# A change to a kernel

A Trainium2 kernel in raw Bass. Each change is traced through the code before it is run; then its result is given, and at the end why.

## The inputs

The reference program's inputs, by name, type and shape:

~~~text
x: float32 [8, 512, 256]
cond_1024: float32 [8, 256]
mask_BxS_bk1: bool [8, 512]
L0_cond_Wq: float32 [256, 256]
L0_cond_bq: float32 [256]
L0_cond_Wk: float32 [256, 256]
L0_cond_bk: float32 [256]
L0_cond_Wv: float32 [256, 256]
L0_cond_bv: float32 [256]
L0_cond_Wo: float32 [256, 256]
L0_cond_bo: float32 [256]
L0_cond_Wln1: float32 [256, 512]
L0_cond_bln1: float32 [512]
L0_cond_Wln2: float32 [256, 512]
L0_cond_bln2: float32 [512]
L0_cond_W1: float32 [256, 1024]
L0_cond_b1: float32 [1024]
L0_cond_W2: float32 [1024, 256]
L0_cond_b2: float32 [256]
L1_cond_W_mod: float32 [256, 1536]
L1_cond_b_mod: float32 [1536]
L1_cond_W_qkv: float32 [256, 3072]
L1_cond_W_out: float32 [1024, 256]
L1_cond_b_out: float32 [256]
L1_cond_W1: float32 [256, 1024]
L1_cond_b1: float32 [1024]
L1_cond_W2: float32 [1024, 256]
L1_cond_b2: float32 [256]
L2_cond_qkv_w: float32 [768, 256]
L2_cond_qkv_b: float32 [768]
L2_cond_proj_w: float32 [256, 256]
L2_cond_proj_b: float32 [256]
L2_cond_fc1_w: float32 [1024, 256]
L2_cond_fc1_b: float32 [1024]
L2_cond_fc2_w: float32 [256, 1024]
L2_cond_fc2_b: float32 [256]
L2_cond_ada_w: float32 [1536, 256]
L2_cond_ada_b: float32 [1536]
L3_cond_norm1_w: float32 [256]
L3_cond_norm1_b: float32 [256]
L3_cond_norm2_w: float32 [256]
L3_cond_norm2_b: float32 [256]
L3_cond_adaln1_W: float32 [256, 768]
L3_cond_adaln1_b: float32 [768]
L3_cond_adaln2_W: float32 [256, 768]
L3_cond_adaln2_b: float32 [768]
L3_cond_in_proj_W: float32 [256, 1024]
L3_cond_conv_w: float32 [512, 1, 4]
L3_cond_conv_b: float32 [512]
L3_cond_x_proj_W: float32 [512, 80]
L3_cond_dt_proj_W: float32 [16, 512]
L3_cond_dt_proj_b: float32 [512]
L3_cond_A_log: float32 [512, 32]
L3_cond_Dp: float32 [512]
L3_cond_out_proj_W: float32 [512, 256]
L3_cond_w1: float32 [256, 384]
L3_cond_w2: float32 [256, 384]
L3_cond_w3: float32 [384, 256]
~~~

## The kernel

This version passes the check below. Parts that the changes do not touch are left out, as marked.

~~~python
import concourse.bass as bass
from concourse import mybir
import math
from contextlib import ExitStack
from dataclasses import dataclass
FP32 = mybir.dt.float32
FP32R = mybir.dt.float32r
BF16 = mybir.dt.bfloat16
U8 = mybir.dt.uint8
ALU = mybir.AluOpType
ACT = mybir.ActivationFunctionType
AX = mybir.AxisListType
P = 128
B, T, D = 8, 512, 256
KEPT = 2
TT = T // P
# ... lines 17 to 30 left out
IC = DI // P
NS = 32
DTR = D // 16
NJ = 2
HB = P // NJ
DTL = NS
TAPS = 4
HID = (int(2 / 3 * 2 * D) + 63) // 64 * 64
HC = HID // P
MOD0, MOD1, MOD2, MOD3 = 0, 4 * DC, 10 * DC, 16 * DC
MODS = 22 * DC
class Semaphores:
# ... lines 43 to 47 left out
        self.each, self.batch = dict(each), 0
# ... lines 49 to 51 left out
    def at(self, name, n):
        lacking = self.lacking.get(name, 0) if self.batch == B - 1 else 0
        return self.of[name], self.batch * self.each.get(name, 0) - lacking + n
BASE, END = 51744, 229344
class Arena:
    def __init__(self, nc, tag, regions):
# ... lines 58 to 60 left out
        self.end = [end for _, end, _ in regions]
    def __call__(self, name, shape, dt):
# ... lines 63 to 66 left out
        assert self.next[n] <= self.end[n], (self.tag, name, self.next[n], self.end[n])
# ... lines 68 to 71 left out
class First:
# ... lines 73 to 77 left out
    scaled: object
# ... lines 79 to 123 left out
class Norm:
    def __init__(self, sb, S, ident, half, eps):
        self.S, self.ident, self.half, self.eps = S, ident, half, eps
# ... lines 127 to 131 left out
    def vector(self, nc, dve, x, n):
        self.stats(nc, dve, x, n)
        self.scaled(nc, dve, x, n)
    def stats(self, nc, dve, x, n):
        S = self.S
# ... lines 137 to 141 left out
    def scaled(self, nc, dve, x, n):
        S = self.S
# ... lines 144 to 149 left out
    def gpsimd(self, nc, pool, n):
        S = self.S
# ... lines 152 to 155 left out
        nc.gpsimd.tensor_tensor(self.rs[:, n, :], self.ve[:, n, :], self.half[:, :], ALU.pow).then_inc(S["rstd"], 1)
    def tensor(self, nc, pe, n, banks):
        S = self.S
# ... lines 159 to 165 left out
        S = self.S
# ... lines 167 to 170 left out
class NormAhead:
# ... lines 172 to 177 left out
    def vector(self, nc, dve, b, n):
        self.stats(nc, dve, b, n)
        self.scaled(nc, dve, b, n)
    def scaled(self, nc, dve, b, n):
        self.norm.scaled(nc, dve, self.of(b), n)
# ... lines 183 to 208 left out
        self.S, self.mod, self.columns = S, mod, columns
# ... lines 210 to 239 left out
def mlp_tensor(nc, pe, S, banks, hT, w1, w2, g, norm, ahead=None):
# ... lines 241 to 267 left out
class Modulation:
    FIRST, REST = range(0, MOD1), range(MOD1, MODS)
    def __init__(self, nc, consts, io, sb, banks):
# ... lines 271 to 280 left out
        sem = nc.alloc_semaphore
# ... lines 282 to 311 left out
    def constants(self, pool):
# ... lines 313 to 318 left out
        nc.gpsimd.memset(self.c["half"][:, :], -0.5).then_inc(s_c, 1)
# ... lines 320 to 372 left out
def narrow_attention_layer(nc, consts, io, tag, mod0, eps, masked, spill, pool_of, regions):
# ... lines 374 to 398 left out
    if True:
        sb = Arena(nc, tag, regions)
# ... lines 401 to 431 left out
        S = Semaphores(pool_of, LN_SEMS + [
            "load", "ones", "ones_in", "late", "cur", "gate_out", "gate_rows", "qk_filled", "v_filled", "qk", "part1", "rest", "part2",
            "part3", "v", "parts_out0", "parts_out1", "parts_out2", "parts_out3", "stacks0", "stacks1", "valid_in",
            "mask_in", "max_filled", "max_taken", "max_high", "max_low", "max_turned", "max_rows", "st_filled",
            "exp", "av", "oT", "turned", "rec", "normed", "oT_norm", "y_filled", "res", "up_filled", "gelu",
            "down_filled", "mlp_out", "mlp_res"], {
# ... lines 438 to 447 left out
        norm = Norm(sb, S, ident, consts["half"], eps)
# ... lines 449 to 658 left out
        first = First(
            S=S, load=load, sync=first_sync, rstd=lambda pool: norm.gpsimd(nc, pool, 0),
            stats=lambda dve: ahead.stats(nc, dve, 0, 0), scaled=lambda dve: ahead.scaled(nc, dve, 0, 0),
# ... lines 662 to 669 left out
        def alone(setup):
            with nc.Block() as block:
# ... lines 672 to 685 left out
                def _(dve):
# ... lines 687 to 691 left out
                    ahead.scaled(nc, dve, 0, 0)
# ... lines 693 to 728 left out
        def mlp_residual(pool, x_b):
            over = lambda row: row.unsqueeze(1).broadcast_to([P, 2, D])
            for k in range(2):
                done = RES_STEPS * k - 2 * RES_STEPS
                half, x_half = tmp[:, k, :, :], x_b[:, 2 * k:2 * k + 2, :]
                pool.wait_ge(*S.at("mlp_out", k - 1))
                nc.gpsimd.tensor_tensor(half, half, over(b2[:, :]), ALU.add).then_inc(S["mlp_res"], 1)
                pool.wait_ge(*S.at("mlp_res", done + 1))
                if gated:
                    nc.gpsimd.tensor_tensor(half, half, over(gates.rows[:, 1, :]), ALU.mult).then_inc(S["mlp_res"], 1)
                    pool.wait_ge(*S.at("mlp_res", done + 2))
                nc.gpsimd.tensor_tensor(x_half, x_half, half, ALU.add).then_inc(S["mlp_res"], 1)
        def sync_batch(sp, b, F):
# ... lines 742 to 748 left out
            for gg in range(1, NG):
                max_rows_in(sp, gg, gg)
                if gated and gg == 1:
# ... lines 752 to 754 left out
                    if spill and b > KEPT:
# ... lines 756 to 780 left out
        def vector_batch(dve, b, F):
# ... lines 782 to 799 left out
            for n in range(LEAD, TILES + GT):
# ... lines 801 to 813 left out
                if F and n == SCALED_AT:
                    F.scaled(dve)
# ... lines 816 to 834 left out
            norm.scaled(nc, dve, x_b, 0)
# ... lines 836 to 1056 left out
def wide_attention_layer(nc, consts, io, tag, mod0, eps, pool_of, regions):
# ... lines 1058 to 1061 left out
    UNITS = PAIRS * TT
# ... lines 1063 to 1073 left out
    if True:
        sb = Arena(nc, tag, regions)
# ... lines 1076 to 1092 left out
        S = Semaphores(pool_of, LN_SEMS + [
            "load", "late", "cur", "gate_out", "gate_rows", "proj_filled", "proj", "st_filled", "neg_max", "exp", "rec",
            "normed", "tr_filled0", "tr_filled1", "probs_T0", "probs_T1", "av", "oT", "y_filled", "res", "up_filled",
            "gelu", "down_filled"], {
            "cur_ahead": 1, "stats": 2 * TT, "aggr": 2 * TT, "var_eps": 2, "rstd": 2, "xn": 2 * TT, "hT_filled": 2 * DC,
            "hT": 2 * DC, "cur": 1, "gate_rows": 16, "proj_filled": PROJ, "proj": PROJ,
# ... lines 1099 to 1101 left out
        norm = Norm(sb, S, ident, consts["half"], eps)
# ... lines 1103 to 1131 left out
        def projected(pair, which, of):
# ... lines 1133 to 1137 left out
            else:
                half = slice(pair % 2 * 2, pair % 2 * 2 + 2)
                nc.scalar.activation(v[:, pair // 2 % 2, half, :].rearrange("p t n -> p (t n)"), of, ACT.Copy)\
# ... lines 1141 to 1193 left out
        first = First(
            S=S, load=load, sync=nothing, rstd=lambda pool: norm.gpsimd(nc, pool, 0),
            stats=lambda dve: ahead.stats(nc, dve, 0, 0), scaled=lambda dve: ahead.scaled(nc, dve, 0, 0),
# ... lines 1197 to 1236 left out
        def vector_batch(dve, b, F):
# ... lines 1238 to 1246 left out
            for u in range(UNITS):
# ... lines 1248 to 1260 left out
                if u == SCALED_AT and more:
                    ahead.scaled(nc, dve, b + 1, 0)
# ... lines 1263 to 1265 left out
                if u == NEXT_SCALED_AT and F:
                    F.scaled(dve)
# ... lines 1268 to 1273 left out
            norm.scaled(nc, dve, x_b, n_mlp)
# ... lines 1275 to 1284 left out
        def scalar_batch(act, b, F):
# ... lines 1286 to 1295 left out
            for u in range(UNITS):
# ... lines 1297 to 1307 left out
                if u in NEXT_AT_UNIT and F:
                    F.modulate(nc, act, NEXT_AT_UNIT.index(u), bank[PROJ_BANK])
                if u in AHEAD_AT_UNIT and more:
                    c = AHEAD_AT_UNIT.index(u)
# ... lines 1312 to 1342 left out
        def tensor_batch(pe, b, F):
# ... lines 1344 to 1386 left out
            def rows_ahead(u):
                if u in NEXT_AT_UNIT and F:
                    c = NEXT_AT_UNIT.index(u)
# ... lines 1390 to 1394 left out
                if u in AHEAD_AT_UNIT and more:
                    c = AHEAD_AT_UNIT.index(u)
# ... lines 1397 to 1511 left out
                @block.tensor
                def _(pe):
                    for b in range(B):
                        S.batch = b
                        tensor_batch(pe, b, F_of(b))
            S.batch = 0
            nc.all_engine_barrier(sems_to_clear=consts["all_sems"])
        return first, body
def mamba_layer(nc, consts, io, tag, mod0, eps, spilled, store, store_half, pool_of, regions):
    ident, ones, mod, x = consts["ident"], consts["ones"], consts["mod"], consts["x"]
    shift1, scale1, gate1, shift2, scale2, gate2 = (k * DC for k in range(6))
    n_mod = 6 * DC
    PAD = TAPS - 1
    GROUPS = NS // NJ
    UNITS = 2 * GROUPS * IC
    OPS = TT * NJ
    DECAYS, HS, HCS, CS = 3, 3, 7, 4
# ... lines 1529 to 1541 stand in the diff
    CUR_AFTER = UNITS // 4
    SKEW = 2
    ROWS = DTL + 2 * NS
    dt_rows = (slice(0, DTL), slice(2 * NS, 2 * NS + DTL))
    c_rows = (slice(DTL, DTL + NS), slice(0, NS))
    b_rows = (slice(DTL + NS, DTL + 2 * NS), slice(NS, 2 * NS))
    x_cols = (slice(0, ROWS), slice(DTL, DTL + ROWS))
    half = lambda k: slice(HB * k, HB * (k + 1))
    def split(i):
        w, g, c = i // (GROUPS * IC), i // IC % GROUPS, i % IC
        return w, g, c
    if True:
        sb = Arena(nc, tag, regions)
        win = sb("win", [P, DC, 2 * DI], FP32)
        xpw = sb("xproj", [P, IC, DTL + ROWS], FP32)
        dtw = sb("dtw", [ROWS, DI], FP32)
        wout = sb("wout", [P, IC, D], FP32)
        w1, w2 = sb("w1", [P, DC, HID], FP32), sb("w2", [P, DC, HID], FP32)
        w3 = sb("w3", [P, HC, D], FP32)
        cw = sb("conv_w", [P, IC, TAPS], FP32)
        cb, dtb, dp = (sb(n, [P, IC], FP32) for n in ("conv_b", "dtb", "dp"))
        a_neg = sb("a_neg", [P, GROUPS, IC, 2], FP32)
# ... lines 1564 to 1569 left out
        dt_rep = sb("dt_rep", [P, 2, IC, 2, T], FP32)
        mid_st, mid_mv = sb("mid_stats", [P, TT, 6], FP32), sb("mid_mean_var", [P, TT, 2], FP32)
        mid_ve, mid_rs, mid_bias = (sb(n, [P, TT], FP32) for n in ("mid_var_eps", "mid_rstd", "mid_bias"))
        S = Semaphores(pool_of, LN_SEMS + [
            "zeroed", "load", "load_a", "a_neg", "gather", "late", "cur", "gate_out", "gate_rows", "pads", "in_filled", "in_taken", "tap0", "taps", "xs",
            "dc_filled", "dc", "bT_filled", "bT", "c_out", "dt_filled", "dt", "y_first", "y_init", "dtx",
            "dtxT_filled", "dtxT_fwd", "dtxT_back", "zero", "c_rep", "dtxB", "dtxB_pool", "dtxB_vec", "decay", "bx_filled", "scan",
            "hc", "hc_last", "norm_bias", "mlp_add", "y_sum", "y_added", "gated", "y_filled", "res", "up_filled", "tanh", "silu", "prod",
            "down_filled"], {
            "cur_ahead": 1, "stats": 2 * TT, "aggr": 2 * TT, "var_eps": 2, "rstd": 2, "xn": 2 * TT, "hT_filled": 2 * DC,
            "hT": 2 * DC, "cur": 1, "gate_rows": 16, "pads": 2, "in_filled": 2 * IC,
            "in_taken": 2 * IC, "tap0": 2 * IC, "taps": 2 * (TAPS - 1) * IC, "xs": 2 * IC, "dc_filled": 2, "dc": 2,
            "bT_filled": 1, "bT": 1, "c_out": 32, "dt_filled": IC, "dt": IC, "y_first": IC, "y_init": IC, "dtx": IC,
            "dtxT_filled": 2 * IC, "dtxT_fwd": IC, "dtxT_back": IC, "dtxB_vec": VEC_OPS, "zero": 1, "c_rep": 16 * NJ * UNITS // IC,
            "dtxB": scaled(UNITS // IC), "dtxB_pool": pool_scaled(UNITS // IC), "decay": 2 * UNITS, "bx_filled": UNITS,
            "scan": UNITS, "hc": UNITS - 1, "hc_last": 1, "norm_bias": 2, "y_sum": UNITS, "y_added": IC, "gated": IC, "y_filled": 2,
            "res": 2 * RES_STEPS + 2, "mlp_add": 2, "up_filled": HC, "tanh": HC, "silu": HC, "prod": HC, "down_filled": 2})
        s_x_in = nc.alloc_semaphore(f"{tag}_x_in")
        s_spill, s_out, x_dram = spilled
# ... lines 1589 to 1594 stand in the diff
        y_psum = psum[:, 4:8, :]
        IN_BANKS = (0, 1, 2, 3)
        DC_BANKS = (6, 7)
        dt_banks = lambda c: psum[:, (0, 2, 4, 0)[c]:(0, 2, 4, 0)[c] + 2, :]
        dtxT_bank = lambda c, w: bank[(2, 4)[c % 2] + w]
        UP_BANKS = ((6, 7), (4, 5), (6, 7))
        bT_psum = psum[:, 6:8, 0:TT * NS]
        c_dram = nc.dram_tensor(f"{tag}_c_dram", (2, NS, T), FP32, kind="Internal").ap()
        norm = Norm(sb, S, ident, consts["half"], eps)
        hT = sb("hT", [P, DC, T], FP32)
        ahead = NormAhead(norm, consts, sb, hT, mod0, n_mod, scale1, shift1)
        dc = sb("dt_and_c", [ROWS, 2, T], FP32)
        gates = Gates(nc, tag, sb, S, mod, [mod0 + gate1, mod0 + gate2])
        tmp = sb("res_tmp", [P, 2, 2, D], FP32)
        x_slot = lambda b: x[:, b % KEPT, :, :]
        hT_mlp = x[:, KEPT + 3, :, :].rearrange("p (c u) d -> p c (u d)", c=DC)
        mlp_tmp = x[:, KEPT + 3, :, :].rearrange("p (k u) d -> p k u d", k=2)
        hid = x[:, KEPT + 4:KEPT + 6, :, :].rearrange("p b t d -> p (b t d)")[:, 0:HC * T].rearrange("p (j t) -> p j t", t=T)
        xp = sb("x_padded", [P, IC, T + 2 * PAD], FP32)
        xs = sb("xs", [P, IC, 2, T], FP32)
        dt_all = sb("dt", [P, IC, 2, T], FP32)
        dtx_B = sb("dtx_B", [P, 2, TT, IC * 2, NJ, HB], FP32)
        decay = sb("decay", [P, DECAYS, 2, T], FP32)
# ... lines 1618 to 1629 stand in the diff
        def load(sp):
            sp.dma_start(win[:, :, :], io[tag + "win"].rearrange("(c p) n -> p c n", p=P)).then_inc(S["load"], 16)
            sp.dma_start(cw[:, :, :], io[tag + "conv_w"].rearrange("(c p) k -> p c k", p=P)).then_inc(S["load"], 16)
            sp.dma_start(cb[:, :], io[tag + "conv_b"]).then_inc(S["load"], 16)
            xpv = io[tag + "xp"].rearrange("(c p) n -> p c n", p=P)
            sp.wait_ge(*S.at("zeroed", 2))
            sp.dma_start(xpw[:, :, c_rows[0]], xpv[:, :, DTR + NS:DTR + 2 * NS]).then_inc(S["load"], 16)
            sp.dma_start(xpw[:, :, b_rows[0]], xpv[:, :, DTR:DTR + NS]).then_inc(S["load"], 16)
            for w, col in ((0, 0), (1, ROWS)):
                sp.dma_start(xpw[:, :, col:col + DTR], xpv[:, :, 0:DTR]).then_inc(S["load"], 16)
                sp.dma_start(dtw[dt_rows[w].start:dt_rows[w].start + DTR, :], io[tag + "dtw"]).then_inc(S["load"], 16)
        LOADS = 9
        def late_sync(sp):
            for to, of in ((wout, "wout"), (w1, "w1"), (w2, "w2"), (w3, "w3")):
                sp.dma_start(to[:, :, :], io[tag + of].rearrange("(c p) n -> p c n", p=P)).then_inc(S["late"], 16)
        def gather_columns(dve):
            for k in range(2):
                nc.vector.tensor_copy(gather[half(k), :], ident[half(k), half(k)]).then_inc(S["gather"], 1)
        def negative_a(act):
            act.wait_ge(*S.at("load_a", 48))
            nc.scalar.activation(a_neg[:, :, :, :], a_neg[:, :, :, :], ACT.Exp).then_inc(S["a_neg"], 1)
            act.wait_ge(*S.at("a_neg", 1))
            nc.scalar.activation(a_neg[:, :, :, :], a_neg[:, :, :, :], ACT.Copy, scale=-1.0).then_inc(S["a_neg"], 1)
            act.wait_ge(*S.at("a_neg", 2))
# ... lines 1654 to 1661 stand in the diff
                                     dtx_T[:, w, t, :].rearrange("p (b d) -> p b d", d=HB), ACT.Copy,
# ... lines 1663 to 1670 stand in the diff
                                        ALU.mult, ALU.mult).then_inc(S["dtxB_pool"], 1)
        def scale_first(dve):
            w, g, _ = split(0)
            for op in range(VEC_OPS):
                t, j = op // NJ, op % NJ
                nc.vector.tensor_scalar(dtx_B[:, 1, t, :, j, :], dtx_T[:, w, t, :].rearrange("p (b d) -> p b d", d=HB),
                                        b_T[:, w, t, NJ * g + j:NJ * g + j + 1], None,
                                        ALU.mult).then_inc(S["dtxB_vec"], 1)
        def decay_unit(i):
            w, g, c = split(i)
            for s in range(2):
                nc.scalar.activation(decay[:, i % DECAYS, s, 1:T], dt_rep[:, w, c, s, 1:T], ACT.Exp,
                                     scale=a_neg[:, g, c, s:s + 1]).then_inc(S["decay"], 1)
        def c_of(i):
            return c_rep[:, i // IC % CS, :].unsqueeze(1).broadcast_to([P, 2, T])
        def fill_bx(i):
            k, c = i // IC, i % IC
            for s in range(2):
                for t in range(TT):
                    last = nc.tensor.transpose(
                        bx_psum(i)[:, s, t * P:(t + 1) * P],
                        dtx_B[:, (k + 1) % 2, t, 2 * c + s, :, :].rearrange("p j d -> p (j d)"), ident[:, :])
            last.then_inc(S["bx_filled"], 1)
        def between_sync(sp):
            sp.wait_ge(*S.at("dc", 2))
            for w in range(2):
                sp.dma_start(c_dram[w], dc[c_rows[w], w, :]).then_inc(S["c_out"], 16)
            for c in range(IC):
# ... lines 1699 to 1706 stand in the diff
            nc.gpsimd.memset(xp[:, :, PAD + T:], 0.0).then_inc(S["pads"], 1)
        rows = lambda k: slice(2 * k, 2 * k + 2)
        cols = lambda k: slice(2 * k * P, (2 * k + 2) * P)
        TAIL_UP = ((2, 3), (6, 7), (4, 5))
        def tail_gpsimd(pool):
            for k in range(2):
                pool.wait_ge(*S.at("aggr", 2 * (k + 1)))
                nc.gpsimd.tensor_scalar(norm.ve[:, 0, rows(k)], norm.mv[:, 0, rows(k), 1], eps, None, ALU.add)\
                    .then_inc(S["var_eps"], 1)
                pool.wait_ge(*S.at("var_eps", k + 1))
                nc.gpsimd.tensor_tensor(norm.rs[:, 0, rows(k)], norm.ve[:, 0, rows(k)], consts["half"][:, rows(k)],
                                        ALU.pow).then_inc(S["rstd"], 1)
        def tail_vector(dve, x_end):
            dve.wait_ge(*S.at("gate_rows", 16))
            for k in range(2):
                dve.wait_ge(*S.at("y_filled", k + 1))
                nc.vector.tensor_tensor(tmp[:, k, :, :], bank[4 + k].rearrange("p (t n) -> p t n", t=2),
# ... lines 1724 to 1739 left out
            for k in range(2):
                for j in range(HC):
                    dve.wait_ge(*S.at("silu", HC * k + j + 1))
# ... lines 1743 to 1745 left out
        def tail_scalar(act):
            act.wait_ge(*S.at("cur", 1))
            act.wait_ge(*S.at("hc", UNITS - 1))
# ... lines 1749 to 1755 left out
            def silu_half(k, j):
                act.wait_ge(*S.at("up_filled", HC * k + j + 1))
# ... lines 1758 to 1764 left out
            for j in range(HC):
                silu_half(1, j)
        def tail_tensor(pe):
# ... lines 1768 to 1791 left out
            for j in range(HC):
                up_half(1, j)
            for k in range(2):
                pe.wait_ge(*S.at("prod", HC * (k + 1)))
                for t in (2 * k, 2 * k + 1):
                    for j in range(HC):
                        last = nc.tensor.matmul(bank[k][:, (t % 2) * D:(t % 2 + 1) * D],
                                                hid[:, j, t * P:(t + 1) * P], w3[:, j, :],
                                                start=(j == 0), stop=(j == HC - 1))
                last.then_inc(S["down_filled"], 1)
        def between_gpsimd(pool, end, begin):
            if not begin:
                tail_gpsimd(pool)
                return
            if begin and end:
                pool.wait_ge(*S.at("scan", UNITS))
                pads(pool)
            if end:
                norm.gpsimd(nc, pool, 1 if begin else 0)
            if begin:
                pool.wait_ge(*S.at("taps", 2 * (TAPS - 1) * IC))
                nc.gpsimd.memset(decay[:, :, :, 0:1], 0.0).then_inc(S["zero"], 1)
                pool.wait_ge(*S.at("bT", 1))
# ... lines 1815 to 1821 stand in the diff
                for j in range(1, TAPS):
                    for w in range(2):
                        if j == 1:
                            dve.wait_ge(*S.at("tap0", 2 * c + w + 1))
                        else:
                            dve.wait_ge(*S.at("taps", 2 * ((TAPS - 1) * c + j - 2) + w + 1))
                        src = xp[:, c, j:j + T] if w == 0 else xp[:, c, T + 2 * PAD - 1 - j:2 * PAD - 1 - j:-1]
                        nc.vector.scalar_tensor_tensor(xs[:, c, w, :], src, cw[:, c, j:j + 1], xs[:, c, w, :],
                                                       ALU.mult, ALU.add).then_inc(S["taps"], 1)
        def between_vector(dve, x_end, nxt, gate):
            end, begin = x_end is not None, nxt < B
            if begin and end:
                gate(0)
                gate(1)
                convolve(dve, range(1))
                gate(2)
                gate(3)
                convolve(dve, range(1, IC))
            elif end:
# ... lines 1841 to 1845 left out
            def dtx(c):
                dve.wait_ge(*S.at("dt", c + 1))
                dve.wait_ge(*S.at("y_init", c + 1))
                nc.vector.tensor_tensor(xs[:, c, :, :], dt_all[:, c, :, :], xs[:, c, :, :], ALU.mult).then_inc(S["dtx"], 1)
# ... lines 1850 to 1858 left out
            if end:
# ... lines 1860 to 1865 left out
            if end:
                norm.scaled(nc, dve, x_end, 1)
            y_init(2)
            y_init(3)
            if end:
                dve.wait_ge(*S.at("cur", 1))
                for c in range(DC):
                    dve.wait_ge(*S.at("hT_filled", DC + c + 1))
                    nc.vector.tensor_scalar(hT_mlp[:, c, :], bank[4 + c], cur[:, scale2 + c:scale2 + c + 1],
                                            cur[:, shift2 + c:shift2 + c + 1], ALU.mult, ALU.add).then_inc(S["hT"], 1)
            dtx(0)
            dve.wait_ge(*S.at("bT_filled", 1))
            nc.vector.tensor_copy(b_T[:, :, :, :].rearrange("p w t n -> p w (t n)"), bT_psum).then_inc(S["bT"], 1)
            dtx(1)
            take_back(0)
            dtx(2)
            take_back(1)
            dtx(3)
            take_back(2)
            take_back(3)
# ... lines 1886 to 1893 stand in the diff
                                           ALU.add, ALU.mult).then_inc(S["silu"], 1)
            dve.wait_ge(*S.at("silu", j + 1 - behind))
            nc.vector.scalar_tensor_tensor(hid[:, j, :], hid[:, j, :], 0.5, bank[UP_BANKS[j][1]],
                                           ALU.mult, ALU.mult).then_inc(S["prod"], 1)
        def take_x(act, banks, scanned=False):
            act.wait_ge(*S.at("pads", 2))
            for c in range(IC):
                act.wait_ge(*S.at("in_filled", c + 1))
                nc.scalar.activation(xp[:, c, PAD:PAD + T], bank[banks[c]], ACT.Copy).then_inc(S["in_taken"], 1)
                if scanned and c == 0:
                    act.wait_ge(*S.at("hc", UNITS - 1))
                    act.wait_ge(*S.at("hc_last", 1))
                act.wait_ge(*S.at("in_taken", c + 1))
                for w in range(2):
                    src = xp[:, c, 0:T] if w == 0 else xp[:, c, T + 2 * PAD - 1:2 * PAD - 1:-1]
                    nc.scalar.activation(xs[:, c, w, :], src, ACT.Identity, bias=cb[:, c:c + 1],
                                         scale=cw[:, c, 0:1]).then_inc(S["tap0"], 1)
        def between_scalar(act, end, begin, nxt):
            if begin and end:
# ... lines 1913 to 1915 left out
            elif end:
# ... lines 1917 to 1921 left out
            def y_first(c):
                act.wait_ge(*S.at("xs", 2 * (c + 1)))
                if end:
# ... lines 1925 to 1931 left out
            def softplus(c):
                act.wait_ge(*S.at("dt_filled", c + 1))
                nc.scalar.activation(dt_all[:, c, :, :], dt_banks(c), ACT.Softplus, bias=dtb[:, c:c + 1])\
# ... lines 1935 to 1944 left out
            y_first(1)
            silu_z(0)
            silu_z(1)
            silu_x(3)
            y_first(2)
            silu_z(2)
            y_first(3)
            silu_z(3)
            for w in range(2):
                act.wait_ge(*S.at("dc_filled", w + 1))
                nc.scalar.activation(dc[:, w, :], bank[DC_BANKS[w]][0:ROWS, :], ACT.Copy).then_inc(S["dc"], 1)
            for c in range(IC):
                softplus(c)
            take_forward(0)
            take_forward(1)
            if not end:
                negative_a(act)
# ... lines 1962 to 1969 stand in the diff
            for q in range(IC):
# ... lines 1971 to 1976 stand in the diff
        def first_decay(act, i, b):
            act.wait_ge(s_dt_rep[split(i)[2]], dt_rep_of(b))
            decay_unit(i)
        def project_in(pe, m, banks=IN_BANKS):
            if m >= IC:
                pe.wait_ge(*S.at("in_taken", IC))
            for c in range(DC):
                last = nc.tensor.matmul(bank[banks[m % IC]], win[:, c, m * P:(m + 1) * P], hT[:, c, :],
                                        start=(c == 0), stop=(c == DC - 1))
            last.then_inc(S["in_filled"], 1)
        def between_tensor(pe, end, begin):
            if end:
                pe.wait_ge(*S.at("gated", IC))
                for t in range(TT):
                    for c in range(IC):
                        last = nc.tensor.matmul(bank[4 + t // 2][:, (t % 2) * D:(t % 2 + 1) * D],
                                                sz[:, c, t * P:(t + 1) * P], wout[:, c, :],
# ... lines 1994 to 2006 left out
            def project_dt(c):
# ... lines 2008 to 2010 left out
                if c == 2 and end:
                    pe.wait_ge(*S.at("hT", 2 * DC))
                if c == 3:
                    pe.wait_ge(*S.at("dt", 1))
                for w in range(2):
                    last = nc.tensor.matmul(dt_banks(c)[:, w, :], dtw[dt_rows[w], c * P:(c + 1) * P],
                                            dc[dt_rows[w], w, :], start=True, stop=True)
                last.then_inc(S["dt_filled"], 1)
            def fill_dtx_T(c):
                pe.wait_ge(*S.at("dtx", c + 1))
                if c < 2:
                    pe.wait_ge(*S.at("dt", c + 2))
                else:
                    pe.wait_ge(*S.at("dtxT_fwd", c - 1))
                    pe.wait_ge(*S.at("dtxT_back", c - 1))
                for w in range(2):
                    for t in range(TT):
                        last = nc.tensor.transpose(dtxT_bank(c, w)[:, t * P:(t + 1) * P], xs[:, c, w, t * P:(t + 1) * P],
                                                   ident[:, :])
# ... lines 2030 to 2036 stand in the diff
            for c in range(IC):
                project_in(pe, IC + c)
            for c in range(IC):
                project_x(c)
            if end:
                pe.wait_ge(*S.at("res", 2 * 2))
                norm.tensor(nc, pe, 1, bank[4:6])
            project_dt(0)
            project_dt(1)
            for w in range(2):
                for t in range(TT):
                    last = nc.tensor.transpose(bT_psum[:, w, t * NS:(t + 1) * NS], dc[b_rows[w], w, t * P:(t + 1) * P],
                                               ident[b_rows[w], b_rows[w]])
            last.then_inc(S["bT_filled"], 1)
            project_dt(2)
            project_dt(3)
            fill_dtx_T(0)
            fill_dtx_T(1)
            if end:
# ... lines 2056 to 2058 left out
            if end:
                up_half(pe, 0, 1).then_inc(S["up_filled"], 1)
            fill_dtx_T(3)
            if end:
# ... lines 2063 to 2065 left out
            first_fill(0)
            pe.wait_ge(*S.at("dtxT_fwd", IC))
            pe.wait_ge(*S.at("dtxT_back", IC))
            first_fill(1)
            if end:
                up_half(pe, 1, 1).then_inc(S["up_filled"], 1)
        def up_half(pe, j, k):
            for c in range(DC):
                last = nc.tensor.matmul(bank[UP_BANKS[j][k]], (w1, w2)[k][:, c, j * P:(j + 1) * P], hT_mlp[:, c, :],
                                        start=(c == 0), stop=(c == DC - 1))
            return last
        def down(pe, t, j):
            return nc.tensor.matmul(bank[4 + t // 2][:, (t % 2) * D:(t % 2 + 1) * D], hid[:, j, t * P:(t + 1) * P],
                                    w3[:, j, :], start=(j == 0), stop=(j == HC - 1))
        def mlp_step(pe, i):
            if i == 1:
                pe.wait_ge(*S.at("prod", 1 - HC))
# ... lines 2083 to 2101 stand in the diff
        FIRST_BANKS = (7, 6, 0, 1)
        def first_sync(sp):
            sp.dma_start(dtb[:, :], io[tag + "dtb"]).then_inc(S["load_a"], 16)
            sp.dma_start(dp[:, :], io[tag + "dp"]).then_inc(S["load_a"], 16)
            sp.dma_start(a_neg[:, :, :, :].rearrange("p g c s -> p (g c s)"), io[tag + "alog"]).then_inc(S["load_a"], 16)
            between_sync(sp)
        def first_tensor_project(pe):
            pe.wait_ge(*S.at("load", 16 * LOADS))
            pe.wait_ge(*S.at("hT", DC))
            for m in range(IC):
                project_in(pe, m, FIRST_BANKS)
        def first_vector_end(dve):
            gather_columns(dve)
            between_vector(dve, None, 0, None)
        def first_scalar_end(act):
            act.wait_ge(*S.at("load_a", 48))
            between_scalar(act, False, True, 0)
        first = First(
            S=S, load=load, sync=first_sync, rstd=lambda pool: norm.gpsimd(nc, pool, 0),
            stats=lambda dve: ahead.stats(nc, dve, 0, 0), scaled=lambda dve: ahead.scaled(nc, dve, 0, 0),
# ... lines 2122 to 2128 left out
        def sync_batch(sp, b):
            begin, x_of_b = about(b)
            if S.batch:
                sp.wait_ge(*S.at("dtxT_filled", 0))
            for k in range(UNITS // IC):
                if k == STORE_AT and b:
                    sp.wait_ge(*S.at("mlp_add", 0))
                    store(sp, b - 1)
                    if begin:
                        sp.wait_ge(s_out, 16 * b)
                        sp.dma_start(x_slot(b + 1), x_dram[b + 1]).then_inc(s_x_in, 16)
                if k == (STORE_AT if b else ROWS_FIRST_AT):
                    gates.rows_in(sp, b)
                w, g, _ = split(k * IC)
                if k >= CS:
                    sp.wait_ge(*S.at("hc", IC * (k - CS + 1)))
                for j in range(NJ):
# ... lines 2146 to 2151 stand in the diff
                sp.wait_ge(*S.at("c_rep", 16 * NJ * (k + 1)))
            if begin:
                between_sync(sp)
            else:
                for k in range(2):
                    sp.wait_ge(*S.at("res", 2 * RES_STEPS + RES_STEPS * (k + 1)))
                    store_half(sp, b, k)
        def gpsimd_batch(pool, b):
# ... lines 2160 to 2183 stand in the diff
                pool.wait_ge(*S.at("scan", i + 1))
                nc.gpsimd.tensor_tensor(hc_of(i), h[:, i % HS, :, :], c_of(i),
                                        ALU.mult).then_inc(S["hc"], 1)
                if i == STATS_AFTER and begin:
                    pool.wait_ge(*S.at("aggr", TT))
                    nc.gpsimd.tensor_scalar(mid_ve[:, :], mid_mv[:, :, 1], eps, None, ALU.add).then_inc(S["var_eps"], 1)
                    pool.wait_ge(*S.at("var_eps", 1))
                    nc.gpsimd.tensor_tensor(mid_rs[:, :], mid_ve[:, :], consts["half"][:, :],
                                            ALU.pow).then_inc(S["rstd"], 1)
                if i == BIAS_AFTER and begin:
                    pool.wait_ge(*S.at("rstd", 1))
                    nc.gpsimd.tensor_scalar(mid_ve[:, :], mid_mv[:, :, 0], -1.0, None, ALU.mult)\
                        .then_inc(S["norm_bias"], 1)
                    pool.wait_ge(*S.at("norm_bias", 1))
                    nc.gpsimd.tensor_tensor(mid_bias[:, :], mid_ve[:, :], mid_rs[:, :], ALU.mult)\
                        .then_inc(S["norm_bias"], 1)
                if i == CUR_AFTER:
# ... lines 2201 to 2205 left out
        def vector_batch(dve, b):
            begin, x_of_b = about(b)
            def scan_unit(i):
                if i == 0 and S.batch:
                    dve.wait_ge(*S.at("zero", 0))
                if i >= FILLED or S.batch:
                    dve.wait_ge(*S.at("bx_filled", i + 1 - FILLED))
                if i >= DECAYED or S.batch:
                    dve.wait_ge(*S.at("decay", 2 * (i + 1 - DECAYED)))
                if i >= HS:
                    dve.wait_ge(*S.at("hc", i - HS + 1))
                both = lambda part: part.rearrange("p s t -> p (s t)")
                nc.vector.tensor_tensor_scan(both(h[:, i % HS, :, :]), both(decay[:, i % DECAYS, :, :]),
                                             both(bx_psum(i)), 0.0, ALU.mult, ALU.add).then_inc(S["scan"], 1)
            def gate(c):
                dve.wait_ge(*S.at("y_sum", UNITS - IC + c + 1))
                nc.vector.tensor_tensor(sz[:, c, :], y_psum[:, c, :], sz[:, c, :], ALU.mult).then_inc(S["gated"], 1)
# ... lines 2223 to 2233 stand in the diff
                                            ALU.mult).then_inc(S["res"], 1)
                if i == STATS_AFTER and begin:
                    if b + 1 >= KEPT:
                        dve.wait_ge(s_x_in, 16 * (b + 2 - KEPT))
                    for t in range(TT):
                        nc.vector.bn_stats(mid_st[:, t, :], x_slot(b + 1)[:, t, :]).then_inc(S["stats"], 1)
                    dve.wait_ge(*S.at("stats", TT))
                    for t in range(TT):
                        nc.vector.bn_aggr(mid_mv[:, t, :], mid_st[:, t, :]).then_inc(S["aggr"], 1)
                if i == UNITS - 1:
                    dve.wait_ge(*S.at("scan", UNITS))
                    dve.wait_ge(*S.at("c_rep", 16 * NJ * (UNITS // IC)))
                    dve.wait_ge(*S.at("y_sum", UNITS - HCS))
                    nc.vector.tensor_tensor(hc_of(i), h[:, i % HS, :, :], c_of(i),
                                            ALU.mult).then_inc(S["hc_last"], 1)
            between_vector(dve, x_of_b, b + 1, gate)
        def scalar_batch(act, b):
            begin, x_of_b = about(b)
            def scales(q):
                k, c = q // IC, q % IC
                if c == 0 and k >= 2:
                    act.wait_ge(*S.at("bx_filled", IC * (k - 1) - FILLED))
                scale_pair(q)
            def decays(i):
                if i >= DECAYS:
# ... lines 2259 to 2270 stand in the diff
                    scales(i + PAIRS_AHEAD)
                if i == SCALED_AFTER and begin:
                    act.wait_ge(*S.at("norm_bias", 2))
                    act.wait_ge(*S.at("bx_filled", UNITS - IC - FILLED))
                    for t in range(TT):
                        nc.scalar.activation(norm.xn[:, t, :], x_slot(b + 1)[:, t, :], ACT.Identity,
                                             bias=mid_bias[:, t:t + 1], scale=mid_rs[:, t:t + 1]).then_inc(S["xn"], 1)
            between_scalar(act, True, begin, b + 1)
        def tensor_batch(pe, b):
            begin, x_of_b = about(b)
            def fill(i):
                k, c = i // IC, i % IC
                if c == 0 and k:
                    pe.wait_ge(*S.at("dtxB", scaled(k)))
                    pe.wait_ge(*S.at("dtxB_pool", pool_scaled(k)))
                if i >= 2:
                    pe.wait_ge(*S.at("scan", i - 1))
                fill_bx(i)
            def y_sum(i):
# ... lines 2290 to 2294 left out
                else:
                    pe.wait_ge(*S.at("hc", i + 1))
                for s in range(2):
                    row = hc_of(i)[:, s, :] if w == 0 else hc_of(i)[:, s, ::-1]
                    last = nc.tensor.matmul(y_psum[half(s), c, :], gather[:, :], row,
                                            start=(w == 0 and g == 0), stop=(w == 1 and g == GROUPS - 1))
# ... lines 2301 to 2306 left out
            for i in range(UNITS):
                if FILLED <= i + 1 < UNITS:
# ... lines 2309 to 2311 left out
                if i in ADDED_AT:
                    y_add(ADDED_AT.index(i))
# ... lines 2314 to 2316 left out
                behind = max(2, BEHIND - max(0, i - CATCH_UP) // 8) if S.batch else 2
# ... lines 2318 to 2397 left out
def _by_group(a_log):
    a = a_log.reshape(IC, 2, HB, NS // NJ, NJ)
    return a.transpose(4, 2, 3, 0, 1).reshape(P, NS // NJ * IC * 2)
# ... lines 2401 to 2432 left out
REGIONS3 = [
# ... lines 2434 to 2436 left out
    (93824, 126592, "dt_rep"),
# ... lines 2438 to 2442 left out
    (180128, 196512, "hc"),
# ... lines 2444 to 2450 left out
def program(nc, io, out):
    for name, dt, rows in (("valid", FP32, B), ("valid16", BF16, B), ("bar16", BF16, B), ("ones16", BF16, 1)):
        io[name] = nc.dram_tensor(f"{name}_dram", (rows, T), dt, kind="Internal").ap()
    with ExitStack() as ctx:
        sb = lambda n, s, d: ctx.enter_context(nc.sbuf_tensor(n, s, d))
        consts = {"x": sb("x_sb", [P, B, TT, D], FP32), "ident": sb("ident", [P, P], FP32),
                  "ones": sb("ones", [P, P], FP32), "mod": sb("mod", [P, B, MODS], FP32),
                  "half": sb("minus_half", [P, TT], FP32)}
# ... lines 2459 to 2461 left out
        s_spill, s_out = nc.alloc_semaphore("spill"), nc.alloc_semaphore("out")
# ... lines 2463 to 2468 left out
        def store(sp, b):
            sp.dma_start(out[b].rearrange("(t p) d -> p t d", p=P), consts["x"][:, b % KEPT, :, :]).then_inc(s_out, 16)
        def store_half(sp, b, k):
            sp.dma_start(out[b].rearrange("(t p) d -> p t d", p=P)[:, 2 * k:2 * k + 2, :],
                         consts["x"][:, b % KEPT, 2 * k:2 * k + 2, :]).then_inc(s_out, 16)
# ... lines 2474 to 2499 left out
~~~

## The check

Each version is built for the chip and then run in the instruction-level simulator with its race detector on. The run must end, and the outputs must be finite and agree with the reference within bounds. A version can fail by a data race, a semaphore race, a deadlock, NaN or inf, wrong values, a read of memory that it has not written, or a refusal by the build. The simulator fills memory that was never written with NaN and refuses most reads of bytes that still belong to an earlier tile.

## Change 1, to the kernel above

~~~diff
--- before.py
+++ after.py
@@ -1529,13 +1529,14 @@
     PAIRS_AHEAD = 6
     RES_STEPS = 2
     ADDED_AT = tuple(range(4 * IC, 8 * IC, IC))
-    pool_ops = lambda k: 1 + k % 2
-    VEC_OPS = 5
-    scaled = lambda groups: sum(OPS - pool_ops(k % GROUPS) for k in range(1, groups + 1)) \
+    pool_ops = lambda k: {0: 2, 1: 4}.get(k, 1 + k % 2)
+    VEC_OPS = 3
+    scaled = lambda groups: sum(OPS - pool_ops(k % (2 * GROUPS)) for k in range(1, groups + 1)) \
         - (VEC_OPS if groups == UNITS // IC else 0)
-    pool_scaled = lambda groups: sum(pool_ops(k % GROUPS) for k in range(1, groups + 1))
-    RESIDUAL_AFTER, ADD_AT, STORE_AT, ROWS_FIRST_AT = (5, 7), (8, 9), 3, 10
-    BEHIND, CATCH_UP = 7, 40
+    pool_scaled = lambda groups: sum(pool_ops(k) for k in range(2, min(groups + 1, 2 * GROUPS))) \
+        + (pool_ops(0) + pool_ops(1) if groups == UNITS // IC else 0)
+    PRODUCTS_AFTER, RESIDUAL_AFTER, ADD_AT, STORE_AT, ROWS_FIRST_AT = (0, 1, 4), (6, 7), (8, 9), 3, 10
+    BEHIND, CATCH_UP = 7, 80
     FILLED = 2
     DECAYED = DECAYS - 1
     STATS_AFTER, BIAS_AFTER, COLUMNS_AFTER, SCALED_AFTER = UNITS // 2, UNITS // 2 + 4, UNITS - 4, UNITS - 4
@@ -1589,6 +1590,8 @@
         s_dt_rep = [nc.alloc_semaphore(f"{tag}_dt_rep{c}") for c in range(IC)]
         PER_CHUNK = 16 * 2 * NJ
         dt_rep_of = lambda b: PER_CHUNK * (b + 1)
+        s_dt_back = nc.alloc_semaphore(f"{tag}_dt_back")
+        dt_back_of = lambda b: PER_CHUNK * IC * (b + 1)
         psum = consts["psum"]
         bank = [psum[:, n, :] for n in range(8)]
         bx_psum = lambda i: psum[:, 2 * (i % 2):2 * (i % 2) + 2, :]
@@ -1618,12 +1621,12 @@
         c_rep = sb("c_rep", [P, CS, T], FP32)
         h_buf = sb("h", [P, HS * 2 * T + SKEW], FP32)
         h = h_buf[:, SKEW:].rearrange("p (r s t) -> p r s t", r=HS, s=2)
-        hc_first = sb("hc", [P, HCS - 3, 2, T], FP32)
+        hc_rest = sb("hc", [P, HCS - 3, 2, T], FP32)
         def hc_of(i):
             n = i % HCS
-            if n < HCS - 3:
-                return hc_first[:, n, :, :]
-            return x[:, KEPT + n - (HCS - 3), :, :].rearrange("p (s u) d -> p s (u d)", s=2)
+            if n >= 3:
+                return hc_rest[:, n - 3, :, :]
+            return x[:, KEPT + n, :, :].rearrange("p (s u) d -> p s (u d)", s=2)
         def zero_gpsimd(pool):
             nc.gpsimd.memset(xpw[:, :, :], 0.0).then_inc(S["zeroed"], 1)
             nc.gpsimd.memset(dtw[:, :], 0.0).then_inc(S["zeroed"], 1)
@@ -1654,8 +1657,8 @@
         def scale_pair(q):
             k, c = q // IC, q % IC
             w, g, _ = split(k * IC)
-            for op in (2 * c, 2 * c + 1)[0:NJ - pool_ops(k) if c == IC - 1 else NJ]:
-                if k == 0 and op < VEC_OPS:
+            for op in (2 * c, 2 * c + 1):
+                if op >= OPS - pool_ops(k) or k == 0 and op < VEC_OPS:
                     continue
                 t, j = op // NJ, op % NJ
                 nc.scalar.activation(dtx_B[:, (k + 1) % 2, t, :, j, :],
@@ -1663,8 +1666,8 @@
                                      scale=b_T[:, w, t, NJ * g + j:NJ * g + j + 1]).then_inc(S["dtxB"], 1)
         def scale_last(k, ops):
             w, g, _ = split(k * IC)
-            t = TT - 1
-            for j in ops:
+            for op in ops:
+                t, j = op // NJ, op % NJ
                 nc.gpsimd.tensor_scalar(dtx_B[:, (k + 1) % 2, t, :, j, :],
                                         dtx_T[:, w, t, :].rearrange("p (b d) -> p b d", d=HB),
                                         b_T[:, w, t, NJ * g + j:NJ * g + j + 1], 1.0,
@@ -1699,8 +1702,13 @@
                 sp.wait_ge(*S.at("dt", c + 1))
                 for s in range(2):
                     for j in range(NJ):
-                        sp.dma_start(dt_rep[half(j), :, c, s, :], dt_all[half(s), c, :, :]).then_inc(s_dt_rep[c], 16)
+                        sp.dma_start(dt_rep[half(j), 0, c, s, :], dt_all[half(s), c, 0, :]).then_inc(s_dt_rep[c], 16)
             sp.wait_ge(*S.at("c_out", 32))
+        def back_sync(sp):
+            for c in range(IC):
+                for s in range(2):
+                    for j in range(NJ):
+                        sp.dma_start(dt_rep[half(j), 1, c, s, :], dt_all[half(s), c, 1, :]).then_inc(s_dt_back, 16)
         def pads(pool):
             nc.gpsimd.memset(xp[:, :, 0:PAD], 0.0).then_inc(S["pads"], 1)
             pool.wait_ge(*S.at("pads", 1))
@@ -1815,7 +1823,8 @@
                 pool.wait_ge(*S.at("dtxT_fwd", IC))
                 pool.wait_ge(*S.at("hT", (2 if end else 1) * DC))
                 pool.wait_ge(*S.at("c_out", 32))
-                scale_last(0, range(NJ - pool_ops(0), NJ))
+                scale_last(0, range(OPS - pool_ops(0), OPS))
+                scale_last(1, range(OPS - pool_ops(1), OPS))
         def convolve(dve, chunks=range(IC)):
             dve.wait_ge(*S.at("pads", 2))
             for c in chunks:
@@ -1886,8 +1895,6 @@
             dve.wait_ge(*S.at("c_out", 32))
             dve.wait_ge(*S.at("dtxT_fwd", IC))
             scale_first(dve)
-            if end:
-                mlp_products(dve, 0, 0)
         def mlp_products(dve, j, behind):
             dve.wait_ge(*S.at("tanh", j + 1 - behind))
             nc.vector.scalar_tensor_tensor(hid[:, j, :], hid[:, j, :], 1.0, bank[UP_BANKS[j][0]],
@@ -1962,8 +1969,6 @@
             first_decay(act, 0, nxt)
             take_forward(2)
             take_forward(3)
-            if end:
-                tanh_up(act, 0, 0)
             act.wait_ge(*S.at("c_out", 32))
             act.wait_ge(*S.at("bT", 1))
             act.wait_ge(*S.at("dtxT_fwd", IC))
@@ -1971,6 +1976,8 @@
                 scale_pair(q)
             for i in range(1, DECAYED):
                 first_decay(act, i, nxt)
+            if end:
+                tanh_up(act, 0, 0)
         def tanh_up(act, j, behind):
             act.wait_ge(*S.at("up_filled", j + 1 - behind))
             nc.scalar.activation(hid[:, j, :], bank[UP_BANKS[j][0]], ACT.Tanh, scale=0.5).then_inc(S["tanh"], 1)
@@ -2030,7 +2037,7 @@
                     last.then_inc(S["dtxT_filled"], 1)
             def first_fill(i):
                 pe.wait_ge(*S.at("dtxB", scaled(UNITS // IC) if end else OPS - pool_ops(0) - VEC_OPS))
-                pe.wait_ge(*S.at("dtxB_pool", pool_scaled(UNITS // IC) if end else pool_ops(0)))
+                pe.wait_ge(*S.at("dtxB_pool", pool_scaled(UNITS // IC) - pool_ops(1) if end else pool_ops(0)))
                 pe.wait_ge(*S.at("dtxB_vec", VEC_OPS))
                 pe.wait_ge(*S.at("dt", IC))
                 fill_bx(i)
@@ -2083,19 +2090,19 @@
                 up_half(pe, 2, 0)
             if i == 2:
                 up_half(pe, 2, 1).then_inc(S["up_filled"], 1)
-            if i == 3:
+            if i == 4:
                 pe.wait_ge(*S.at("prod", 2 - HC))
                 for t in (0, 2):
                     for j in range(2):
                         down(pe, t, j)
-            if i == 4:
+            if i == 5:
                 pe.wait_ge(*S.at("prod", 0))
                 down(pe, 0, 2)
                 for j in range(HC):
                     last = down(pe, 1, j)
                 last.then_inc(S["down_filled"], 1)
                 down(pe, 2, 2)
-            if i == 5:
+            if i == 6:
                 for j in range(HC):
                     last = down(pe, 3, j)
                 last.then_inc(S["down_filled"], 1)
@@ -2146,6 +2153,8 @@
                     sp.dma_start(c_rep[half(j), k % CS, :],
                                  c_dram[w, NJ * g + j, :].unsqueeze(0).broadcast_to([HB, T]))\
                         .then_inc(S["c_rep"], 16)
+                if k == 0:
+                    back_sync(sp)
                 if k == CS - 1 and b == 0:
                     late_sync(sp)
                     gates.columns_out(sp)
@@ -2160,24 +2169,24 @@
             begin, x_of_b = about(b)
             for i in range(UNITS - 1):
                 k = i // IC + 1
-                if i % IC == (1 if k == 1 else 0) and k < UNITS // IC:
-                    if k >= 2:
-                        pool.wait_ge(*S.at("bx_filled", IC * (k - 1) - FILLED))
-                    scale_last(k, (NJ - pool_ops(k),))
-                if i % IC == (2 if k == 1 else 1) and k < UNITS // IC and pool_ops(k) == 2:
-                    scale_last(k, (NJ - 1,))
+                if i % IC == 0 and 2 <= k < UNITS // IC:
+                    pool.wait_ge(*S.at("bx_filled", IC * (k - 1) - FILLED))
+                    scale_last(k, (OPS - pool_ops(k),))
+                if i % IC == 1 and 2 <= k < UNITS // IC and pool_ops(k) == 2:
+                    scale_last(k, (OPS - 1,))
                 if i % IC == 0:
                     pool.wait_ge(*S.at("c_rep", 16 * NJ * (i // IC + 1)))
-                if i == 0:
+                if i == 3:
                     for c in range(IC):
                         pool.wait_ge(s_dt_rep[c], dt_rep_of(b))
+                    pool.wait_ge(s_dt_back, dt_back_of(b))
                 if i in ADD_AT and S.batch:
                     k = ADD_AT.index(i)
                     x_half = x_slot(b - 1)[:, 2 * k:2 * k + 2, :]
                     pool.wait_ge(*S.at("res", k - 1))
                     nc.gpsimd.tensor_tensor(x_half, x_half, mlp_tmp[:, k, :, :], ALU.add).then_inc(S["mlp_add"], 1)
                     pool.wait_ge(*S.at("mlp_add", k - 1))
-                if i == HCS - 3 and b == 0:
+                if i == 0 and b == 0:
                     pool.wait_ge(s_spill, 16 * (B - KEPT))
                 if i >= HCS:
                     pool.wait_ge(*S.at("y_sum", i - HCS + 1))
@@ -2223,11 +2232,10 @@
             for i in range(UNITS):
                 scan_unit(i)
                 w, g, c = split(i)
-                if i in (1, 3) and S.batch:
-                    mlp_products(dve, (i + 1) // 2, HC)
+                if i in PRODUCTS_AFTER and S.batch:
+                    mlp_products(dve, PRODUCTS_AFTER.index(i), HC)
                 if i in RESIDUAL_AFTER and S.batch:
                     k = RESIDUAL_AFTER.index(i)
-                    dve.wait_ge(s_dt_rep[IC - 1], dt_rep_of(b))
                     dve.wait_ge(*S.at("down_filled", k - 1))
                     nc.vector.tensor_tensor(mlp_tmp[:, k, :, :], bank[4 + k].rearrange("p (t n) -> p t n", t=2),
                                             gates.rows[:, 1, :].unsqueeze(1).broadcast_to([P, 2, D]),
@@ -2259,12 +2267,14 @@
                     act.wait_ge(*S.at("scan", i - DECAYS + 1))
                 if i < IC:
                     act.wait_ge(s_dt_rep[i], dt_rep_of(b))
+                if i == UNITS // 2:
+                    act.wait_ge(s_dt_back, dt_back_of(b))
                 decay_unit(i)
             for q in range(IC, PAIRS_AHEAD):
                 scales(q)
             for i in range(UNITS):
-                if i in (1, 3) and S.batch:
-                    tanh_up(act, (i + 1) // 2, HC)
+                if i in PRODUCTS_AFTER[1:] and S.batch:
+                    tanh_up(act, PRODUCTS_AFTER.index(i), HC)
                 if i + DECAYED < UNITS:
                     decays(i + DECAYED)
                 if i + PAIRS_AHEAD < UNITS:
~~~

### Trace

1. The hunks, in order.
 - Constants: `pool_ops`, `VEC_OPS` 5 to 3, `scaled`, `pool_scaled`, new `PRODUCTS_AFTER`, `RESIDUAL_AFTER` (5,7) to (6,7), `CATCH_UP` 40 to 80.
 - New `s_dt_back` and `dt_back_of`.
 - `hc_of`: ring slots 0-2 now in x, slots 3-6 in the "hc" tensor.
 - `scale_pair` and `scale_last`: op selection.
 - `between_sync` copies only direction 0 of dt; `back_sync` copies direction 1.
 - Pool, between: also scales group 1, into dtx_B buffer 0.
 - Vector and Scalar, between: `mlp_products(dve, 0, 0)` leaves, `tanh_up` moves to the end.
 - `first_fill` count; `mlp_step` indices 3,4,5 to 4,5,6.
 - `sync_batch` calls `back_sync` at k = 0.
 - Pool body: group conditions, dt wait at i = 3, spill wait at i = 0.
 - Vector body: a dt_rep wait removed. Scalar body: back wait at unit 64, new tanh places.

2. Op counts. IC = 4, GROUPS = 16, UNITS = 128, OPS = 8, HC = 3. Group 0: Vector ops 0-2, Scalar 3,4,5, Pool 6,7. Group 1: Scalar 0-3, Pool 4-7. Group 2: Scalar 0-6, Pool 7. Group 3: Scalar 0-5, Pool 6,7. Group 31 matches group 3. Every op has exactly one owner. `first_fill` waits 8-2-3 = 3 Scalar increments in the first pass, which is what the skip test leaves.

3. dtxB counts over a batch. Groups 1 to 31 run in the body and group 0 of the next batch follows; `k % (2 * GROUPS)` maps 32 to 0, giving 6, minus 3. `scaled(1)` = 4, `scaled(2)` = 11. These agree with step 2.

4. dtxB_pool. Groups 2 to 31 come in the body, then groups 0 and 1 of the next batch. `pool_scaled(1)` has range(2,2), so 0: at batch b that is b times the batch total, met only when the previous between part finished group 1. `pool_scaled(2)` = 1, for op 7 of group 2. At 32 the range ends at 31, plus 6. `first_fill` subtracts 4, leaving exactly group 0. All increments come from one queue, in that order, so no other increment can meet the wait.

5. Does batch 0 read Pool's group 1 with a wait of 0? The first pass runs ahead of the body, and the attention layer shown ends with `all_engine_barrier(sems_to_clear=...)`. Scan 0 of batch 0 has no wait on bx_filled or decay either (`i >= FILLED or S.batch`), so the same boundary carries such data already: it orders every engine's earlier compute before the body. The boundary's own lines for this transition are partly left out.

6. Does the early group 1 overwrite live bytes? It writes dtx_B[:, 0, t = 2,3]. Buffer 0 last held group 31, read by fills 124-127. Pool first does `wait_ge(*S.at("scan", UNITS))`, and scan 127 follows fill 127. Inputs: dtx_T[:, 0], covered by dtxT_fwd at 4, and b_T, covered by bT. The waits on hT and c_out also stand before the write. The region table for buffer 0 is left out, including what the previous layer holds there.

7. Buffer reuse in the body. For k = 2 at i = 4 Pool waits bx_filled 2. Fills 0 and 1 count in the preceding part, so fills 2 and 3 give 2; group 0's buffer 1 is free. For k = 31, i = 120, the wait is 118, meaning fills through 119, the end of group 29 in the same buffer. Closed.

8. dt copies. Front: 2*2 DMAs per chunk times 16 = 64 = PER_CHUNK. Back: 16 DMAs times 16 = 256 = 64*4. The Trainium skill's DMA page warns that a shared semaphore shows nothing at intermediate values; here both waits ask for the full total, and the next batch's DMAs are issued only after Scalar has passed unit 64. Direction 1 is first read by `decay_unit(64)`, after the new wait at `i == UNITS // 2`.

9. Back copies as readers of dt_all. The Sync queue waited for dt at 4 in `between_sync`, or the layer boundary stands before it. Next writer under dt_all's own name: softplus in the following between part, on Scalar, after its unit-64 wait. The write to dt_rep[:, 1] follows the previous batch's last decays, because dt depends on gated, y_sum, scan and decay 127.

10. Why did Pool wait for dt at i = 0? "hc" and "dt" are both 16384 bytes a partition, so an alias is plausible: the printed tensors exceed the 177600 bytes from BASE to END. Does moving the wait to i = 3 expose it? Pool units 0,1,2 now write x[2], x[3], x[4]; unit 3 is the first in hc_rest, and both front and back waits stand before it. DVE's last product, 127 % 7 = 1, goes to x[3]. The alias with anything written before unit 3 cannot be read, but c_rep and h[0] were already written in the old code without waiting for all dt copies.

11. x slots. At b = 0 the spill wait moved to i = 0, ahead of the first write of x[2]. hT_mlp is x[5], hid x[6:8]; slots 2-4 are disjoint from them. In later batches unit 126 (slot 0) and its reader y_sum finished before gated, hence before the new batch.

12. MLP products. Product 0: `at("tanh", -2)` one batch on equals 3b+1, the moved tanh. Product 1 after scan 1 needs tanh 1 at Scalar i = 1, whose up_filled comes from the between part. Product 2 after scan 4: PE fills banks 6,7 at steps 1 and 2 after product 0 (`prod`, 1-HC); Scalar at i = 4 takes it. Scalar before that waits for scan 3 and bx_filled 2, neither needing product 2. No cycle.

13. Down. Step 4 waits for product 1, so banks 4,5 are read out before being overwritten. Step 5 waits for product 2, made after scan 4; PE's fill(6) needs only scans 0-4. t = 0 ends before t = 1 starts in bank 4, likewise 2 and 3 in bank 5. Residual 0 after scan 6 waits for down_filled from step 5; residual 1 after scan 7 for step 6.

14. y_sum(0) writes bank 4 from PE i = 7. Fill(8) proves only scan 6, not residual 0. The wait lines of y_sum are left out. Old residual 1, after scan 7, was equally unproven by fill(9) before y_sum(1), so an explicit res wait had to exist for unit 1; for unit 0 it cannot be read. Banks 6,7 are safe through the prod wait of step 5.

15. Removed dt wait on Vector: the residual writes x[5], which no dt copy touches, and scan 6 already follows decays that waited for all four front chunks. `CATCH_UP` 80: behind is 7 to i = 87 and 2 from 120. Pool's hc(i) needs y_sum(i-7), done at PE iteration i, before a fill that depends on it.

16. Weighing. Counts, rings and orders agree throughout. The riskiest new access is Pool's group 1 write into buffer 0 in the between part, closed by the scan, bT and dtxT_fwd waits. Left open are the unseen region table and y_sum's waits, either of which could surface as a data race. The forecast is a pass.

Verdict before the run: it passes the check (chance of passing: 73 in 100).

### Result

The version passed the check. It also gave the right result on a Trainium2 chip.

## Why change 1 passed

A near version deadlocked:

~~~text
DeadlockException: Deadlock detected!
simulate(): machine quiescent with 20 timeline(s) still parked — deadlock:
  core 0 I-26612: parked on SemWait { wait: SyncWait { sync_type: semaphore, id: 204, ant_name: Some("body1_44"), wait_mode: sem_ge_imm, wait_value: Some(8), wait_reg: None }, receive_overhead_ns: 0 }
  core 0 I-27934: parked on SemWait { wait: SyncWait { sync_type: semaphore, id: 203, ant_name: Some("body1_43"), wait_mode: sem_ge_imm, wait_value: Some(5), wait_reg: None }, receive_overhead_ns: 35 }
[cut]
~~~

From that version to this one:

~~~diff
--- before.py
+++ after.py
@@ -1534,5 +1534,6 @@
     scaled = lambda groups: sum(OPS - pool_ops(k % (2 * GROUPS)) for k in range(1, groups + 1)) \
         - (VEC_OPS if groups == UNITS // IC else 0)
-    pool_scaled = lambda groups: sum(pool_ops(k % (2 * GROUPS)) for k in range(1, groups + 1))
+    pool_scaled = lambda groups: sum(pool_ops(k) for k in range(2, min(groups + 1, 2 * GROUPS))) \
+        + (pool_ops(0) + pool_ops(1) if groups == UNITS // IC else 0)
     PRODUCTS_AFTER, RESIDUAL_AFTER, ADD_AT, STORE_AT, ROWS_FIRST_AT = (0, 1, 4), (6, 7), (8, 9), 3, 10
     BEHIND, CATCH_UP = 7, 80
@@ -2037,5 +2038,5 @@
             def first_fill(i):
                 pe.wait_ge(*S.at("dtxB", scaled(UNITS // IC) if end else OPS - pool_ops(0) - VEC_OPS))
-                pe.wait_ge(*S.at("dtxB_pool", pool_scaled(UNITS // IC) if end else pool_ops(0)))
+                pe.wait_ge(*S.at("dtxB_pool", pool_scaled(UNITS // IC) - pool_ops(1) if end else pool_ops(0)))
                 pe.wait_ge(*S.at("dtxB_vec", VEC_OPS))
                 pe.wait_ge(*S.at("dt", IC))
~~~

The place most easily broken is the Pool count that `fill(4)` waits for. Group 1's four Pool ops now run in the between part, before the batch that uses them. In the body Pool adds only for groups 2 to 31: 15·1 + 15·2 = 45. The new `pool_scaled` starts at `range(2, ...)`, so `pool_scaled(1)` is 0 and `pool_scaled(2)` is 1. The 6 for groups 0 and 1 come only at the end, total 51.

The near version's sum began at group 1, so `fill(4)` waited for 4 above the batch's base. Pool gives 1 at i = 4, then waits for scan 5. Scan unit 4 needs bx_filled 3, which is `fill(4)` itself. The missing increments need later fills, so the cycle is closed.

The message fits. Likely `body1_43` with value 5 is "scan" (Pool at i = 4), and `body1_44` with value 8 is "hc" (Sync at k = 5, `IC * (k - CS + 1)` = 8). They are neighbours in the list, but the names are inferred.

In `first_fill` the near version waited for 51 instead of 47. That only delays it until group 1 is scaled, and by the printed lines makes no cycle (not run alone). The deciding rule comes from the code: a wait may count only increments that can arrive before it.

The trace in hindsight. Step 4 decided it: it puts groups 0 and 1 at the end of the batch's count and gets 0, 1 and the 4 subtracted. Step 2's ownership and step 7's buffer waits (2 and 118) recount correctly.



Step 5 rests on left-out boundary lines, steps 6 and 10 on the unseen region table, and step 14 guesses that y_sum waits for the residual ("had to exist"). The pass shows that the simulator found no race there. The correct chip run shows a right result, without proving those orders.

To carry over. When a group's work moves into the part before a batch, recompute every cumulative wait target from the increments the producer can have made by then, and check that the batch total still matches.
